# A change to a kernel

A Trainium2 kernel in Tile for eight cores. Each change is traced through the code before it is run; then its result is given, and at the end why.

## The inputs

From the reference program:

~~~python
kernel_name = 'mk_vit_tower_d1_tok_img1024_r4_361add'
~~~

The reference program's inputs, by name, type and shape, before any split over the cores:

~~~text
x: bfloat16 [16, 1, 1024, 256]
L0_tok_W1: bfloat16 [256, 128]
L0_tok_b1: bfloat16 [128]
L0_tok_W2: bfloat16 [128, 1]
L0_tok_b2: bfloat16 [1]
L0_attn_W_k: bfloat16 [256, 256]
L0_attn_W_v: bfloat16 [256, 256]
L0_attn_W_q: bfloat16 [256, 256]
L0_ffn_W1: bfloat16 [8, 1024, 256]
L0_ffn_b1: bfloat16 [8, 1024]
L0_ffn_W2: bfloat16 [8, 256, 1024]
L0_ffn_b2: bfloat16 [8, 256]
~~~

## The kernel

This version passes the check below.

~~~python
import concourse.bass as bass
import concourse.tile as tile
from concourse import mybir
from concourse.libnrt import PhysicalAddress, get_dma_mask_from_physical, logical_to_physical_core_id
from concourse.masks import make_identity
F32 = mybir.dt.float32
BF = mybir.dt.bfloat16
AF = mybir.ActivationFunctionType
OP = mybir.AluOpType
ET = mybir.EngineType
T = 16
D = 256
NH = 16
HW = 1024
def input_shard_spec():
    c = ("core_a", "core_b", "hbm")
    return {
        "x": (None, None, c, None),
        "L0_ffn_W1": (c, None, None),
        "L0_ffn_b1": (c, None),
        "L0_ffn_W2": (c, None, None),
        "L0_ffn_b2": (c, None),
    }
def kernel(tc, ins, outs):
    nc = tc.nc
    x = ins["x"]
    out = outs[0]
    PE, ACT, DVE, POOL = nc.tensor, nc.scalar, nc.vector, nc.gpsimd
    BATCHES = [(0, 2), (2, 4), (4, 6)] + [(u, u + 1) for u in range(6, T)]
    GROUPS = [(u, u + 2) for u in range(0, 8, 2)] + [(u, u + 1) for u in range(8, T)]
    from contextlib import ExitStack
    with ExitStack() as es:
        es.enter_context(nc.allow_low_precision(reason="bf16 state and activations"))
        cp = es.enter_context(tc.sbuf_pool(name="const", bufs=1))
        sp = es.enter_context(tc.sbuf_pool(name="state", bufs=2))
        wp = es.enter_context(tc.sbuf_pool(name="work", bufs=2))
        xs = cp.tile([128, T, D], BF, name="xs")
        xv = x[:, 0, :, :].rearrange("t b d -> b t d")
        wn = cp.tile([128, 3, 2, D], BF, name="wn")
        w1 = cp.tile([128, 8, D], BF, name="w1")
        w2 = cp.tile([128, 2, 1024], BF, name="w2")
        b1 = cp.tile([128, 8], BF, name="b1")
        b2 = cp.tile([128, D], BF, name="b2")
        def ldx(eng, i):
            eng.dma_start(out=xs[:, 4 * i:4 * i + 4, :], in_=xv[:, 4 * i:4 * i + 4, :])
        def ldw(eng, i):
            nm = ("L0_attn_W_k", "L0_attn_W_q", "L0_attn_W_v")[i]
            eng.dma_start(out=wn[:, i], in_=ins[nm][:, :].rearrange("(c p) d -> p c d", p=128))
        ident = cp.tile([128, 128], BF, name="ident")
        nident = cp.tile([128, 128], BF, name="nident")
        eps = cp.tile([128, 1], F32, name="eps")
        sel = cp.tile([128, 128], BF, name="sel")
        mhalf = cp.tile([128, 4], F32, name="mhalf")
        scr = cp.tile([128, 1], F32, name="scr")
        wT = cp.tile([128, 2, 3 * D], BF, name="wT")
        xT = cp.tile([128, 2, T * 128], BF, name="xT")
        cdiag = cp.tile([128, 128], BF, name="cdiag")
        coff = cp.tile([128, 128], BF, name="coff")
        dg = cp.tile([128, T, 128], BF, name="dg")
        ev = cp.tile([128, T], F32, name="ev")
        vr = cp.tile([128, T], F32, name="vr")
        sd = cp.tile([128, T], F32, name="sd")
        wr = cp.tile([128, 2, 3 * D], BF, name="wr")
        qs = cp.tile([128, T, D], BF, name="qs")
        kn = cp.tile([128, T, D], BF, name="kn")
        mr = cp.tile([128, 2 * D], BF, name="mr")
        mg = cp.tile([128, 2 * D], BF, name="mg")
        cg = cp.tile([128, D], BF, name="cg")
        mall = cp.tile([128, 8, 2 * D], BF, name="mall")
        call = cp.tile([128, 8, D], BF, name="call")
        ybuf = cp.tile([128, T, D], BF, name="ybuf")
        recv = [cp.tile([128, 7, t1 - t0, D], BF, name=f"recv{t0}") for (t0, t1) in BATCHES]
        hbuf = cp.tile([128, T, D], BF, name="hbuf")
        st = cp.tile([128, T, 6], F32, name="st")
        mv = cp.tile([128, T, 2], F32, name="mv")
        rs = cp.tile([128, T], F32, name="rs")
        ks = cp.tile([128, T, 32], F32, name="ks")
        st2 = cp.tile([128, T, 6], F32, name="st2")
        mv2 = cp.tile([128, T, 2], F32, name="mv2")
        ve2 = cp.tile([128, T], F32, name="ve2")
        rs2 = cp.tile([128, T], F32, name="rs2")
        w2T = cp.tile([128, 8, D], BF, name="w2T")
        kb = cp.tile([128, T, D], BF, name="kb")
        kr = cp.tile([128, T, 32], BF, name="kr")
        groups = [list(range(8))]
        es.enter_context(tc.manual_schedule(engines={ET.PE, ET.Activation, ET.DVE, ET.Pool}))
        POOL.memset(b2[:], 0.0)
        for i in range(2):
            nc.sync.dma_start(out=xs[:, 2 * i:2 * i + 2, :], in_=xv[:, 2 * i:2 * i + 2, :])
        ldw(nc.scalar, 0)
        ldx(nc.scalar, 1)
        ldw(nc.sync, 2)
        ldw(nc.sync, 1)
        ldx(nc.sync, 2)
        ldx(nc.sync, 3)
        nc.sync.dma_start(out=w2[:], in_=ins["L0_ffn_W2"][0].rearrange("(c p) o -> p c o", p=128))
        nc.sync.dma_start(out=w1[:], in_=ins["L0_ffn_W1"][0].rearrange("(c p) d -> p c d", p=128))
        nc.sync.dma_start(out=b1[:], in_=ins["L0_ffn_b1"][0].rearrange("(c p) -> p c", p=128))
        nc.sync.dma_start(out=b2[0:1, :], in_=ins["L0_ffn_b2"][:, :])
        DVE.memset(eps[:], 1e-5)
        ACT.activation(scr[:], eps[:], AF.Sqrt)
        make_identity(nc, ident[:])
        DVE.tensor_scalar(nident[:], ident[:], -1.0, None, OP.mult)
        POOL.memset(coff[:], -1.0 / D)
        DVE.tensor_tensor(cdiag[:], ident[:], coff[:], OP.add)
        POOL.memset(sel[:], 0.0)
        POOL.memset(sel[0:1, :], 1.0)
        POOL.memset(mhalf[:], -0.5)
        POOL.memset(cg[:], 0.0)
        def rstt(b):
            DVE.scalar_tensor_tensor(ks[:, 4 * b:4 * b + 4, :], sd[:, 4 * b:4 * b + 4].unsqueeze(2).broadcast_to([128, 4, 32]), 1e-6, ks[:, 4 * b:4 * b + 4, :], OP.mult, OP.add)
            DVE.tensor_tensor(ks[:, 4 * b:4 * b + 4, :], ks[:, 4 * b:4 * b + 4, :], sd[:, 4 * b:4 * b + 4].unsqueeze(2).broadcast_to([128, 4, 32]), OP.mult)
        def rstt_pool(b):
            k3 = ks[:, 4 * b:4 * b + 4, :]
            POOL.tensor_tensor(k3, k3, sd[:, 4 * b:4 * b + 4].unsqueeze(2).broadcast_to([128, 4, 32]), OP.mult)
            POOL.tensor_tensor(k3, k3, ev[:, 4 * b:4 * b + 4].unsqueeze(2).broadcast_to([128, 4, 32]), OP.add)
        def rrec(b, t0=0, t1=4):
            DVE.reciprocal(kr[:, 4 * b + t0:4 * b + t1, :].rearrange("p t n -> p (t n)"), ks[:, 4 * b + t0:4 * b + t1, :].rearrange("p t n -> p (t n)"))
        def knmul(b, t0=0, t1=4):
            n = t1 - t0
            DVE.tensor_tensor(
                kn[:, 4 * b + t0:4 * b + t1, :].rearrange("p t (c j n) -> p (t c) j n", c=2, j=8),
                kb[:, 4 * b + t0:4 * b + t1, :].rearrange("p t (c j n) -> p (t c) j n", c=2, j=8),
                kr[:, 4 * b + t0:4 * b + t1, :].rearrange("p t (c n) -> p (t c) n", c=2).unsqueeze(2).broadcast_to([128, 2 * n, 8, NH]),
                OP.mult)
        def diag(t, eng):
            if eng is POOL:
                POOL.tensor_tensor(dg[:, t, :], nident[:], vr[:, t:t + 1].broadcast_to([128, 128]), OP.mult)
            elif eng is ACT:
                ACT.activation(dg[:, t, :], nident[:], AF.Copy, scale=vr[:, t:t + 1])
            else:
                DVE.tensor_scalar(dg[:, t, :], nident[:], vr[:, t:t + 1], None, OP.mult)
        p1 = es.enter_context(tc.psum_pool(name="p1", bufs=1))
        def bank(name):
            return p1.tile([128, 512], F32, name=name)
        rot = {"a": 0, "b": 0}
        ROT = {"a": ("A0", "A1", "z"), "b": ("sqp", "qp", "pt", "dps0")}
        def rbank(r):
            rot[r] += 1
            return bank(ROT[r][(rot[r] - 1) % len(ROT[r])])
        def bfv(t):
            return t[:].bitcast(BF)
        if True:
            POOLSQ = (0, 1, 3, 5)
            ACTSQ = (2,)
            pks = {}
            sqs = {}
            wps = {}
            def wtr(m):
                wps[m] = bfv(rbank("a"))[:, 0:512].rearrange("p (a c b) -> p a c b", a=2, c=2)
                for kc in range(2):
                    for c in range(2):
                        PE.transpose(wps[m][:, kc, c, :], wn[:, m, c, kc * 128:(kc + 1) * 128], ident[:])
            def wcp(m, kc, eng):
                o_ = wr[:, kc, m * D:(m + 1) * D].rearrange("p (c j n) -> p c j n", c=2, j=8)
                i_ = wps[m][:, kc].rearrange("p c (n j) -> p c j n", j=8)
                (ACT.copy if eng is ACT else DVE.tensor_copy)(o_, i_)
            def wcen(m):
                p = rbank("b")[:].rearrange("p (a c) -> p a c", a=2)
                for kc in range(2):
                    for k2 in range(2):
                        PE.matmul(p[:, kc, :], (cdiag if k2 == kc else coff)[:], wr[:, k2, m * D:(m + 1) * D], start=k2 == 0, stop=k2 == 1)
                wps[m] = p
            def wfin(m):
                ACT.copy(wT[:, :, m * D:(m + 1) * D], wps[m])
            def m_trans0(nm, u):
                p = bfv(bank(nm)).rearrange("p (u c h i) -> p u c h i", u=2, c=2, h=2)
                for v in range(2):
                    for c in range(2):
                        for hc in range(2):
                            PE.transpose(p[:, v, c, hc, :], w2[:, hc, (2 * (u + v) + c) * 128:(2 * (u + v) + c + 1) * 128], ident[:])
                wps[10 + u] = p
            def m_tcopy(u, eng=None):
                v = u % 2
                (DVE.tensor_copy if eng is DVE else ACT.copy)(w2T[:, 2 * u:2 * u + 2, :].rearrange("p c (h o) -> p c h o", h=2), wps[10 + u - v][:, v])
            def stats(u):
                for t in (2 * u, 2 * u + 1):
                    DVE.bn_stats(st[:, t, :], xs[:, t, :])
            def aggr(u):
                for t in (2 * u, 2 * u + 1):
                    DVE.bn_aggr(mv[:, t, :], st[:, t, :])
            def vareps(a, b):
                DVE.tensor_scalar(vr[:, a:b], mv[:, a:b, 1], 1e-5, None, OP.add)
            def stdv(a, b):
                ACT.activation(sd[:, a:b], vr[:, a:b], AF.Sqrt)
            pts0 = {}
            def xtr(u):
                pts0[u] = bfv(rbank("a"))[:, 0:512].rearrange("p (a c b) -> p a c b", a=2, c=2)
                for i in range(2):
                    for kc in range(2):
                        PE.transpose(pts0[u][:, i, kc, :], xs[:, 2 * u + i, kc * 128:(kc + 1) * 128], ident[:])
            def xcp(u, eng):
                o_ = xT[:, :, 2 * u * 128:(2 * u + 2) * 128].rearrange("p k (i b) -> p i k b", i=2)
                (ACT.copy if eng is ACT else DVE.tensor_copy)(o_, pts0[u])
            def kproj(u):
                pk = rbank("b")[:].rearrange("p (a c) -> p a c", a=2)
                for i in range(2):
                    t = 2 * u + i
                    for kc in range(2):
                        PE.matmul(pk[:, i, :], xT[:, kc, t * 128:(t + 1) * 128], wT[:, kc, 0:D], start=kc == 0, stop=kc == 1)
                pks[u] = pk
            def kcopy(u):
                ACT.copy(kb[:, 2 * u:2 * u + 2, :], pks[u])
                sqs[u] = hbuf[:, 2 * u:2 * u + 2, :]
                kv = kb[:, 2 * u:2 * u + 2, :]
                if u in ACTSQ:
                    ACT.activation(sqs[u], pks[u], AF.Square)
                else:
                    if u in POOLSQ:
                        POOL.tensor_tensor(sqs[u], kv, kv, OP.mult)
            def dsq(u):
                kv = kb[:, 2 * u:2 * u + 2, :]
                DVE.tensor_tensor(sqs[u], kv, kv, OP.mult)
            kps = {}
            def kred(b):
                kp = rbank("a")[:, 0:128]
                for i in range(2):
                    sv = sqs[2 * b + i].rearrange("p t (c j n) -> p j t c n", c=2, j=8)
                    for j in range(8):
                        PE.matmul(kp[:, i * 64:(i + 1) * 64].rearrange("p (t c n) -> p t c n", t=2, c=2), ident[:], sv[:, j], start=j == 0 and i == 0, stop=j == 7, skip_group_check=True)
                kps[b] = kp
            def ksqrt(b):
                ACT.activation(ks[:, 4 * b:4 * b + 4, :].rearrange("p t n -> p (t n)"), kps[b], AF.Sqrt)
            warm = bank("dps1")
            def fill2(n):
                w = bank("A0")
                for i in range(n):
                    PE.matmul(w[:, 0:128], ident[:], nident[:], start=True, stop=True, skip_group_check=True)
            def fill(n):
                for i in range(n):
                    PE.matmul(warm[:, 0:128], ident[:], nident[:], start=True, stop=True, skip_group_check=True)
            fill(14)
            xtr(0)
            stats(0)
            xcp(0, DVE)
            wtr(0)
            wcp(0, 0, ACT)
            wcp(0, 1, DVE)
            xtr(1)
            fill(2)
            xcp(1, DVE)
            wcen(0)
            wfin(0)
            aggr(0)
            xtr(2)
            xcp(2, DVE)
            wtr(2)
            wcp(2, 0, ACT)
            wcp(2, 1, ACT)
            kproj(0)
            kcopy(0)
            stats(1)
            for u in range(1, 8):
                if u == 4:
                    aggr(2)
                    aggr(3)
                if u == 5:
                    aggr(4)
                    aggr(5)
                    vareps(4, 12)
                    DVE.tensor_scalar(ev[:, 4:12], vr[:, 4:12], 1e-6, None, OP.mult)
                if u + 2 < 8:
                    xtr(u + 2)
                    xcp(u + 2, DVE)
                if u == 2:
                    wtr(1)
                    aggr(1)
                    vareps(0, 4)
                if u == 3:
                    wcen(2)
                    wcp(1, 0, ACT)
                    wcp(1, 1, ACT)
                    stdv(0, 4)
                kproj(u)
                kcopy(u)
                if u == 3:
                    wfin(2)
                    kred(0)
                if u == 4:
                    ksqrt(0)
                    wcen(1)
                    stats(5)
                if u == 5:
                    wfin(1)
                    stdv(4, 12)
                    dsq(4)
                    rstt(0)
                    DVE.reciprocal(rs[:, 0:12], sd[:, 0:12])
                if u <= 3:
                    stats(u + 1)
                if u == 4:
                    for t in (1, 2, 3):
                        diag(t, POOL)
                if u == 6:
                    kred(1)
        S = [None, None]
        Q = {}
        dps = {}
        def bj(ap):
            return ap.rearrange("p (j n) -> p j n", j=8).unsqueeze(2).broadcast_to([128, 8, 8, NH])
        def v4(ap):
            return ap.rearrange("p (j i n) -> p j i n", j=8, i=8)
        def vproj(t):
            for h in range(2):
                if t in VSET[1:]:
                    d = dbank[h][:, (t - VSET[0]) * 128:(t - VSET[0] + 1) * 128]
                else:
                    dbank[h] = bank(f"dps{h}")
                    d = dbank[h][:, 0:128]
                for kc in range(2):
                    PE.matmul(d, xT[:, kc, t * 128:(t + 1) * 128], wT[:, kc, 2 * D + h * 128:2 * D + (h + 1) * 128], start=(kc == 0 and t not in VSET[1:]), stop=(kc == 1 and t == 0), skip_group_check=True)
                dps[t, h] = d
        VSET = (1, 2, 3)
        dbank = {}
        qp = {}
        def qproj(t):
            if t % 2 == 0:
                qp[t // 2] = bank("z" if t == 2 else "qp")
            p = qp[t // 2][:, (t % 2) * D:(t % 2 + 1) * D]
            for kc in range(2):
                PE.matmul(p, xT[:, kc, t * 128:(t + 1) * 128], wT[:, kc, D:2 * D], start=kc == 0, stop=kc == 1)
        def qcopy(t):
            p = qp[t // 2][:, (t % 2) * D:(t % 2 + 1) * D]
            if True:
                ACT.activation(qs[:, t, :], p, AF.Copy, scale=rs[:, t:t + 1])
        sqp = {}
        sls = {}
        def qred(t, h, j0=0, j1=8):
            if h == 0 and j0 == 0:
                sqp[t] = bank("qp" if t == T - 1 else "sqp")[:, 0:D]
            for j in range(j0, j1):
                PE.matmul(sqp[t][:, h * 128:(h + 1) * 128], ident[:], Q[t, h][:, j * 128:(j + 1) * 128], start=(h == 0 and j == 0), stop=j == 7, skip_group_check=True)
        def sqv(t):
            return sqp[t].rearrange("p (c i n) -> p c i n", c=2, i=8)
        def silu_a(t):
            sl = wp.tile([128, D], BF, name="sl")
            ACT.activation(sl[:].rearrange("p (c n i) -> p c i n", c=2, i=8), sqv(t), AF.Silu)
            sls[t] = [sl]
        def silu_b(t, eng=None):
            sc = wp.tile([128, D], BF, name="sc")
            (DVE.tensor_copy if eng is DVE else ACT.copy)(sc[:].rearrange("p (c n i) -> p c i n", c=2, i=8), sqv(t))
            sls[t].append(sc)
        def silu(t):
            silu_a(t)
            silu_b(t)
        os_ = {}
        def post_o(t):
            os_[t] = wp.tile([128, D], BF, name="o")
            DVE.tensor_tensor(os_[t][:], sls[t][0][:], sls[t][1][:], OP.mult)
        def post_h(t):
            DVE.tensor_tensor(hbuf[:, t, :], os_[t][:], xs[:, t, :], OP.add)
        def post_s(t):
            DVE.bn_stats(st2[:, t, :], hbuf[:, t, :])
        def post_a(t):
            DVE.bn_aggr(mv2[:, t, :], st2[:, t, :])
        def group_of(t):
            for (a, b) in GROUPS:
                if a <= t < b:
                    return a, b
        def post_v(t):
            a, b = group_of(t)
            if t == b - 1:
                DVE.tensor_scalar(ve2[:, a:b], mv2[:, a:b, 1], 1e-5, None, OP.add)
                power(a, b)
        def power(a, b):
            POOL.tensor_tensor(rs2[:, a:b], ve2[:, a:b], mhalf[:, 0:b - a], OP.pow)
        def power4(b):
            POOL.tensor_tensor(rs[:, 4 * b:4 * b + 4], vr[:, 4 * b:4 * b + 4], mhalf[:], OP.pow)
        hns = {}
        pts = {}
        hTs = {}
        zs = {}
        def hnorm(t, eng):
            hn = wp.tile([128, 128], BF, name="hn", bufs=4)
            if eng is POOL:
                POOL.tensor_tensor(hn[:], ident[:], rs2[:, t:t + 1].broadcast_to([128, 128]), OP.mult)
            elif eng is DVE:
                DVE.tensor_scalar(hn[:], ident[:], rs2[:, t:t + 1], None, OP.mult)
            else:
                ACT.activation(hn[:], ident[:], AF.Copy, scale=rs2[:, t:t + 1])
            hns[t] = hn
        def htrans(us, nm="pt"):
            pt = bank(nm)[:].rearrange("p (a k b) -> p a k b", a=2, k=2)
            for i, u in enumerate(us):
                for kc in range(2):
                    PE.matmul(pt[:, i, kc, :], hbuf[:, u, kc * 128:(kc + 1) * 128], hns[u][:], start=(i == 0 and kc == 0), stop=True, skip_group_check=True)
            pts[us[0]] = pt
        def hcopy(us, eng=None):
            n = len(us)
            hT = wp.tile([128, 2, 2, 128], BF, name="hT")
            (DVE.tensor_copy if eng is DVE else ACT.copy)(hT[:, 0:n], pts[us[0]][:, 0:n])
            for i, u in enumerate(us):
                hTs[u] = hT[:, i]
        def zpre(us, zb):
            n = len(us)
            PE.matmul(zb[:, 0:n * D], ident[:], hbuf[:, us[0]:us[0] + n, :].rearrange("p t d -> p (t d)"), start=True, stop=False, skip_group_check=True)
            for i, u in enumerate(us):
                PE.matmul(zb[:, i * D:(i + 1) * D], sel[:], call[:, u // 2, :], start=False, stop=False, skip_group_check=True)
        def zpost(u, z):
            for kc in range(2):
                PE.matmul(z, hTs[u][:, kc, :], mall[:, u // 2, kc * D:(kc + 1) * D], start=False, stop=kc == 1, skip_group_check=True)
        def zmm(us, nm="z"):
            zb = bank(nm)
            zpre(us, zb)
            for i, u in enumerate(us):
                zpost(u, zb[:, i * D:(i + 1) * D])
            zs[us[0]] = zb
        def ycopy(us, eng=None):
            n = len(us)
            (DVE.tensor_copy if eng is DVE else ACT.copy)(ybuf[:, us[0]:us[0] + n, :].rearrange("p t d -> p (t d)"), zs[us[0]][:, 0:n * D])
        rts = {}
        hcs = {}
        def rawt(u, nm):
            rts[u] = bfv(bank(nm))[:, 0:256].rearrange("p (k b) -> p k b", k=2)
            for kc in range(2):
                PE.transpose(rts[u][:, kc, :], hbuf[:, u, kc * 128:(kc + 1) * 128], ident[:])
        def rawcopy(u):
            hT = wp.tile([128, 2, 2, 128], BF, name="hT")
            ACT.copy(hT[:, 0], rts[u])
            hTs[u] = hT[:, 0]
        def rawpre(u, nm):
            zs[u] = bank(nm)
            zpre([u], zs[u])
        def rawhc(u):
            hcs[u] = wp.tile([128, D], F32, name="hc")
            ACT.copy(hcs[u][:], zs[u][:, 0:D])
        def rawpost(u):
            zpost(u, zs[u][:, D:2 * D])
        def rawy(u):
            DVE.scalar_tensor_tensor(ybuf[:, u, :], zs[u][:, D:2 * D], rs2[:, u:u + 1], hcs[u][:], OP.mult, OP.add)
        P = {}
        U = {}
        dd = {}
        A = {}
        def mulP(t, h):
            P[h] = wp.tile([128, HW], BF, name=f"P{h}", bufs=1)
            for c in range(2):
                r = slice(c * 512, (c + 1) * 512)
                k = kn[:, t, h * 128 + c * 64:h * 128 + (c + 1) * 64].rearrange("p (j n) -> p j n", j=4).unsqueeze(2).broadcast_to([128, 4, 8, NH])
                DVE.tensor_tensor(P[h][:, r].rearrange("p (j i n) -> p j i n", j=4, i=8), S[h][:, r].rearrange("p (j i n) -> p j i n", j=4, i=8), k, OP.mult)
        def red(t, h):
            for j in range(8):
                PE.matmul(dps[t, h], dg[:, t, :], P[h][:, j * 128:(j + 1) * 128], start=False, stop=j == 7, skip_group_check=True)
        def delta(t, h):
            dd[h] = wp.tile([128, 128], BF, name=f"d{h}")
            if t == 0:
                DVE.tensor_copy(dd[h][:], dps[t, h])
            else:
                ACT.copy(dd[h][:], dps[t, h])
        def mulU(t, h):
            U[h] = wp.tile([128, HW], BF, name=f"U{h}")
            DVE.tensor_tensor(
                v4(U[h][:]), dd[h][:].rearrange("p (i n) -> p i n", i=8).unsqueeze(1).broadcast_to([128, 8, 8, NH]),
                bj(kn[:, t, h * 128:(h + 1) * 128]), OP.mult)
        def addS():
            for c in range(2):
                A[0, c] = bank(f"A{c}")
                PE.matmul(A[0, c][:], ident[:], S[0][:, c * 512:(c + 1) * 512], start=True, stop=False)
        def addU():
            for c in range(2):
                PE.matmul(A[0, c][:], ident[:], U[0][:, c * 512:(c + 1) * 512], start=False, stop=True)
        def addV():
            A[1] = wp.tile([128, HW], BF, name="A1")
            DVE.tensor_tensor(A[1][:], S[1][:], U[1][:], OP.add)
        def tanh(t, h):
            Sn = sp.tile([128, HW], BF, name=f"S{h}", bufs=3)
            if t == 0:
                ACT.activation(Sn[:], U[h][:], AF.Tanh)
            elif h == 0:
                for c in range(2):
                    ACT.activation(Sn[:, c * 512:(c + 1) * 512], A[0, c][:], AF.Tanh)
            else:
                for c in range(2):
                    ACT.activation(Sn[:, c * 512:(c + 1) * 512], A[1][:, c * 512:(c + 1) * 512], AF.Tanh)
            S[h] = Ss[t, h] = Sn
        Ss = {}
        def mulQ(t, h, eng, j0=0, j1=8):
            if (t, h) not in Q:
                Q[t, h] = wp.tile([128, HW], BF, name=f"Q{h}", bufs=3)
            k = qs[:, t, h * 128 + j0 * 16:h * 128 + j1 * 16].rearrange("p (j n) -> p j n", n=NH).unsqueeze(2).broadcast_to([128, j1 - j0, 8, NH])
            r = slice(j0 * 128, j1 * 128)
            eng.tensor_tensor(Q[t, h][:, r].rearrange("p (j i n) -> p j i n", i=8, n=NH), Ss[t, h][:, r].rearrange("p (j i n) -> p j i n", i=8, n=NH), k, OP.mult)
        mp = {}
        def m_mm(hc, c0, c1):
            if hc not in mp:
                mp.setdefault("m", bank("z") if "m" not in mp else mp["m"])
                mp[hc] = mp["m"][:, hc * D:(hc + 1) * D]
            for c in range(c0, c1):
                PE.matmul(mp[hc], w1[:, c, hc * 128:(hc + 1) * 128], w2T[:, c, :], start=(c == 0 and hc == 0), stop=c == 7, skip_group_check=True)
        def m_copy():
            ACT.copy(mr[:], mp["m"][:])
        def m_cen():
            mp["c"] = bank("z")
            for kc in range(2):
                for k2 in range(2):
                    PE.matmul(mp["c"][:, kc * D:(kc + 1) * D], (cdiag if k2 == kc else coff)[:], mr[:, k2 * D:(k2 + 1) * D], start=k2 == 0, stop=k2 == 1)
        def m_fin():
            ACT.copy(mg[:], mp["c"][:])
        def m_bias(c0, c1):
            if c0 == 0:
                mp["b"] = bank("pt")[:, 0:D]
            for c in range(c0, c1):
                if c < 8:
                    PE.matmul(mp["b"], b1[:, c:c + 1].broadcast_to([128, 128]), w2T[:, c, :], start=c == 0, stop=False)
                else:
                    PE.matmul(mp["b"], sel[:], b2[:], start=False, stop=True)
        def m_bhi():
            ACT.copy(cg[0:1, :], mp["b"][0:1, :])
        with tc.collective(replica_groups=groups, shared_outs=[mall[:], call[:]] + [rv[:] for rv in recv], sems=3 + len(BATCHES)) as cc:
            def m_send(i):
                dst, src = ((mall, mg), (call, cg))[i]
                cc.remote_dma_broadcast_einops(dst[:], src[:], remote_sem=cc.sems[i], repeat="R p f -> S p R f")
                cc.wait_inc(cc.sems[i], 16, acquire=[dst[:]])
            def send(bi):
                t0, t1 = BATCHES[bi]
                sem = cc.sems[2 + bi]
                for arm in tc.SwitchCoreId([ET.Pool, ET.SP], n=256):
                    rank = arm.logical % 8
                    node = arm.node_id_4
                    base = arm.logical - rank
                    phys = [logical_to_physical_core_id(base + r, node) for r in range(8)]
                    if rank != 0:
                        dst = PhysicalAddress.from_phys(phys[0])
                        cc.remote_dma(
                            recv[bi][:, rank - 1], ybuf[:, t0:t1, :], remote_sem=sem,
                            pid=dst.pnc, routing_id=dst.rid, local_sem=cc.sems[2 + len(BATCHES)],
                            dma_engine_mask=get_dma_mask_from_physical(phys[rank], phys[0]))
                        if bi == len(BATCHES) - 1:
                            n = bin(get_dma_mask_from_physical(phys[rank], phys[0])).count("1")
                            cc.wait_inc(
                                cc.sems[2 + len(BATCHES)], n * len(BATCHES), acquire_for_writing=[ybuf[:]],
                                block_collective=True)
                    else:
                        ov = out[t0:t1].rearrange("t b d -> b t d")
                        nc.sync.dma_start(out=ov[0:128], in_=ybuf[:, t0:t1, :])
                        inc = sum(bin(get_dma_mask_from_physical(phys[r], phys[0])).count("1") for r in range(1, 8))
                        cc.wait_inc(sem, inc, acquire=[recv[bi][:]])
                        for t in range(t0, t1):
                            nc.sync.dma_start(out=out[t, 128:].rearrange("(r p) d -> p r d", p=128), in_=recv[bi][:, :, t - t0, :])
            done = [0]
            QDVE = ()
            QSPL = range(9, 14)
            def do_y(us, eng=None):
                ycopy(us, eng)
                sends(us)
            def sends(us):
                for u in us:
                    if u == BATCHES[done[0]][1] - 1:
                        send(done[0])
                        done[0] += 1
            def hstep(u):
                return u + 5 if u <= 7 else u + 4
            def m_all(f, *a):
                return lambda: f(*a)
            PRE_ACT = {
                1: [m_all(qcopy, 1), m_all(qcopy, 2)],
                2: [m_all(m_tcopy, 3)],
                3: [m_all(m_copy)],
                5: [m_all(m_fin)],
            }
            EARLY_ACT = {
                1: [m_all(qcopy, 3), m_all(m_tcopy, 2)],
                5: [m_all(m_bhi)],
            }
            EARLY_X1 = {
                2: [m_all(m_mm, 0, 0, 4)],
                3: [m_all(m_mm, 0, 4, 8), m_all(m_mm, 1, 4, 8)],
                4: [m_all(m_cen)],
                5: [m_all(m_bias, 4, 9)],
            }
            EARLY_X2 = {
                2: [m_all(m_mm, 1, 0, 4)],
                4: [m_all(m_bias, 0, 4)],
            }
            def stat1(t):
                DVE.bn_stats(st[:, t, :], xs[:, t, :])
            def stat_end():
                for u in (6, 7):
                    aggr(u)
                DVE.tensor_scalar(vr[:, 12:16], mv[:, 12:16, 1], 1e-5, None, OP.add)
            def sd3():
                DVE.tensor_tensor(sd[:, 12:16], vr[:, 12:16], rs[:, 12:16], OP.mult)
            EXTRA = {
                1: [m_all(m_tcopy, 0, DVE), m_all(m_tcopy, 1, DVE), m_all(rrec, 1, 0, 2)],
                2: [m_all(rrec, 1, 2, 4), m_all(stat1, 12), m_all(stat1, 13)],
                3: [m_all(knmul, 1)],
                4: [m_all(stat1, 14), m_all(stat1, 15), m_all(stat_end)],
                5: [m_all(rrec, 2, 0, 2)],
                6: [m_all(rrec, 2, 2, 4), m_all(sd3)],
                7: [m_all(knmul, 2), m_all(rstt, 3)],
                8: [m_all(rrec, 3)],
                9: [m_all(knmul, 3)],
            }
            ADIAG = {4: 11, 7: 12, 8: 13, 9: 14, 10: 15}
            dsq(6)
            vproj(0)
            qproj(0)
            ksqrt(1)
            rrec(0, 0, 1)
            dsq(7)
            rstt_pool(1)
            qcopy(0)
            kred(2)
            kred(3)
            ksqrt(2)
            ksqrt(3)
            qproj(1)
            rrec(0, 1, 4)
            knmul(0, 0, 1)
            rstt_pool(2)
            for t in range(4, 11):
                diag(t, POOL)
            m_trans0("sqp", 0)
            m_trans0("pt", 2)
            for u in VSET:
                vproj(u)
            qproj(2)
            qproj(3)
            for t in range(T):
                last = t == T - 1
                hns_t, hcs_t, zs_t = [[u for u in range(T) if hstep(u) == t - d] for d in (0, 1, 2)]
                if t > 0:
                    mulP(t, 0)
                    red(t, 0)
                if t >= 3:
                    post_s(t - 3)
                if hcs_t:
                    htrans(hcs_t)
                if zs_t:
                    for i, u in enumerate(zs_t):
                        zpost(u, zs[zs_t[0]][:, i * D:(i + 1) * D])
                if 3 <= t and not last:
                    qproj(t + 1)
                for f in EARLY_X1.get(t, ()):
                    f()
                if t > 0:
                    mulP(t, 1)
                    red(t, 1)
                    addS()
                for f in EARLY_X2.get(t, ()):
                    f()
                if t == 0:
                    ACT.activation(scr[:], eps[:], AF.Silu)
                delta(t, 0)
                if t >= 2:
                    silu(t - 2)
                if hcs_t:
                    hcopy(hcs_t)
                for u in hns_t:
                    hnorm(u, ACT)
                for f in PRE_ACT.get(t, ()):
                    f()
                delta(t, 1)
                if zs_t:
                    ycopy(zs_t)
                    if not last:
                        sends(zs_t)
                if 3 <= t and not last:
                    qcopy(t + 1)
                if t - 1 in QSPL:
                    mulQ(t - 1, 1, DVE, 7, 8)
                for f in EXTRA.get(t, ()):
                    f()
                mulU(t, 0)
                if t >= 3:
                    post_a(t - 3)
                if t >= 2:
                    post_o(t - 2)
                if t >= 3:
                    post_v(t - 3)
                if last:
                    sends(zs_t)
                    hnorm(12, POOL)
                    mulQ(14, 1, POOL, 0, 4)
                    mulQ(14, 1, DVE, 4, 8)
                mulU(t, 1)
                if t >= 2:
                    post_h(t - 2)
                if t > 0:
                    addU()
                    addV()
                if t == 0:
                    knmul(0, 1, 4)
                for f in EARLY_ACT.get(t, ()):
                    f()
                if t in ADIAG:
                    diag(ADIAG[t], ACT)
                tanh(t, 0)
                if last:
                    zmm(hcs_t)
                    ycopy(hcs_t)
                    htrans([11, 12])
                    pts[12] = pts[11][:, 1:2]
                    hcopy([11])
                tanh(t, 1)
                if t in (5, 6):
                    m_send(t - 5)
                if t == 4:
                    power4(3)
                if not last:
                    mulQ(t, 0, POOL)
                    if t in QSPL:
                        mulQ(t, 1, POOL, 0, 7)
                    elif t not in QDVE and t != 14:
                        mulQ(t, 1, POOL)
                if t + 1 < T and t + 1 not in VSET:
                    vproj(t + 1)
                if t == 0:
                    pass
                if 1 <= t and not last:
                    qred(t - 1, 0)
                    qred(t - 1, 1)
                if hcs_t and not last:
                    zs[hcs_t[0]] = bank("z")
                    zpre(hcs_t, zs[hcs_t[0]])
            def post_o_direct(t):
                os_[t] = wp.tile([128, D], BF, name="o")
                DVE.tensor_tensor(
                    os_[t][:].rearrange("p (c n i) -> p c i n", c=2, i=8),
                    sls[t][0][:].rearrange("p (c n i) -> p c i n", c=2, i=8), sqv(t), OP.mult)
            qred(14, 0)
            mulQ(15, 0, DVE, 0, 4)
            mulQ(15, 0, POOL, 4, 8)
            sends([10])
            zs[11] = bank("dps0")
            zpre([11], zs[11])
            zpost(11, zs[11][:, 0:D])
            qred(14, 1)
            post_s(13)
            hcopy([12], DVE)
            post_a(13)
            ycopy([11])
            silu_a(14)
            mulQ(15, 1, DVE, 0, 4)
            post_v(13)
            mulQ(15, 1, DVE, 4, 8)
            sends([11])
            zs[12] = bank("dps1")
            zpre([12], zs[12])
            zpost(12, zs[12][:, 0:D])
            rawt(13, "A1")
            do_y([12])
            rawcopy(13)
            qred(15, 0)
            qred(15, 1)
            rawpre(13, "A0")
            rawpost(13)
            post_o_direct(14)
            post_h(14)
            rawt(14, "pt")
            rawpre(14, "z")
            post_s(14)
            silu_a(15)
            rawhc(13)
            rawcopy(14)
            rawpost(14)
            rawhc(14)
            post_a(14)
            post_v(14)
            post_o_direct(15)
            rawy(13)
            sends([13])
            post_h(15)
            rawt(15, "A1")
            rawpre(15, "dps0")
            post_s(15)
            rawcopy(15)
            rawpost(15)
            rawhc(15)
            post_a(15)
            post_v(15)
            rawy(14)
            sends([14])
            rawy(15)
            sends([15])
~~~

## The check

Each version is built for the chip and then run in the instruction-level simulator with its race detector on. The run must end, and the outputs must be finite and agree with the reference within bounds. A version can fail by a data race, a semaphore race, a deadlock, NaN or inf, wrong values, a read of memory that it has not written, or a refusal by the build. The simulator fills memory that was never written with NaN and refuses most reads of bytes that still belong to an earlier tile. Tile gives a tile its slot at its first write; tiles of one tag take their slots in the order in which the code first writes them, while other ready work may be reordered; a deadlock over slots is found when the kernel is built.

## Change 1, to the kernel above

~~~diff
--- before.py
+++ after.py
@@ -327,7 +327,7 @@
         sls = {}
         def qred(t, h, j0=0, j1=8):
             if h == 0 and j0 == 0:
-                sqp[t] = bank("qp" if t == T - 1 else "sqp")[:, 0:D]
+                sqp[t] = bank("qp" if t in (0, T - 1) else "sqp")[:, 0:D]
             for j in range(j0, j1):
                 PE.matmul(sqp[t][:, h * 128:(h + 1) * 128], ident[:], Q[t, h][:, j * 128:(j + 1) * 128], start=(h == 0 and j == 0), stop=j == 7, skip_group_check=True)
         def sqv(t):
@@ -481,12 +481,12 @@
             r = slice(j0 * 128, j1 * 128)
             eng.tensor_tensor(Q[t, h][:, r].rearrange("p (j i n) -> p j i n", i=8, n=NH), Ss[t, h][:, r].rearrange("p (j i n) -> p j i n", i=8, n=NH), k, OP.mult)
         mp = {}
-        def m_mm(hc, c0, c1):
+        def m_mm(hc, cs):
             if hc not in mp:
                 mp.setdefault("m", bank("z") if "m" not in mp else mp["m"])
                 mp[hc] = mp["m"][:, hc * D:(hc + 1) * D]
-            for c in range(c0, c1):
-                PE.matmul(mp[hc], w1[:, c, hc * 128:(hc + 1) * 128], w2T[:, c, :], start=(c == 0 and hc == 0), stop=c == 7, skip_group_check=True)
+            for c in cs:
+                PE.matmul(mp[hc], w1[:, c, hc * 128:(hc + 1) * 128], w2T[:, c, :], start=(c == 4 and hc == 0), stop=c == 3, skip_group_check=True)
         def m_copy():
             ACT.copy(mr[:], mp["m"][:])
         def m_cen():
@@ -554,22 +554,23 @@
                 return lambda: f(*a)
             PRE_ACT = {
                 1: [m_all(qcopy, 1), m_all(qcopy, 2)],
-                2: [m_all(m_tcopy, 3)],
+                2: [m_all(m_tcopy, 0)],
                 3: [m_all(m_copy)],
                 5: [m_all(m_fin)],
             }
             EARLY_ACT = {
                 1: [m_all(qcopy, 3), m_all(m_tcopy, 2)],
+                2: [m_all(m_tcopy, 3), m_all(m_tcopy, 1)],
                 5: [m_all(m_bhi)],
             }
             EARLY_X1 = {
-                2: [m_all(m_mm, 0, 0, 4)],
-                3: [m_all(m_mm, 0, 4, 8), m_all(m_mm, 1, 4, 8)],
+                3: [m_all(m_mm, 0, (6, 7, 0, 1)), m_all(m_mm, 1, (6, 7, 0, 1))],
                 4: [m_all(m_cen)],
                 5: [m_all(m_bias, 4, 9)],
             }
             EARLY_X2 = {
-                2: [m_all(m_mm, 1, 0, 4)],
+                2: [m_all(m_mm, 0, (4, 5)), m_all(m_mm, 1, (4, 5))],
+                3: [m_all(m_mm, 0, (2, 3)), m_all(m_mm, 1, (2, 3))],
                 4: [m_all(m_bias, 0, 4)],
             }
             def stat1(t):
@@ -581,8 +582,8 @@
             def sd3():
                 DVE.tensor_tensor(sd[:, 12:16], vr[:, 12:16], rs[:, 12:16], OP.mult)
             EXTRA = {
-                1: [m_all(m_tcopy, 0, DVE), m_all(m_tcopy, 1, DVE), m_all(rrec, 1, 0, 2)],
-                2: [m_all(rrec, 1, 2, 4), m_all(stat1, 12), m_all(stat1, 13)],
+                1: [m_all(rrec, 1, 0, 2), m_all(stat1, 12)],
+                2: [m_all(rrec, 1, 2, 4), m_all(stat1, 13)],
                 3: [m_all(knmul, 1)],
                 4: [m_all(stat1, 14), m_all(stat1, 15), m_all(stat_end)],
                 5: [m_all(rrec, 2, 0, 2)],
~~~

### Trace

1. The diff, hunk by hunk.
 - `qred`: `sqp[0]` moves from PSUM tag `sqp` to tag `qp`; t = 15 already used `qp`.
 - `m_mm`: takes a tuple of chunks; `start` moves from c = 0 to c = 4 (hc = 0 only), `stop` from c = 7 to c = 3. Touches bank `z`, `w1`, `w2T`.
 - `PRE_ACT[2]`: `m_tcopy(3)` becomes `m_tcopy(0)`.
 - `EARLY_ACT[2]`: new, `m_tcopy(3)` then `m_tcopy(1)`.
 - `EARLY_X1` and `EARLY_X2` at t = 2 and 3: the `m_mm` calls are regrouped.
 - `EXTRA[1]`: loses the two DVE `m_tcopy` calls and gains `stat1(12)`; `EXTRA[2]` loses `stat1(12)`.

2. Tag `qp`, one slot (`bufs=1`). Its tiles from the prologue's end, in code order:
 - `qp[0]`, written by `qproj(0)` and `qproj(1)`; `qproj(2)` takes `"z" if t == 2`, and `qproj(3)` shares that tile.
 - new: `sqp[0]`, first written by `qred(0, 0)` at the end of t = 1.
 - `qp[2]`, first written by `qproj(4)`, called at t = 3 through `if 3 <= t and not last: qproj(t + 1)`.
 Is `qp[0]` still to be read when `sqp[0]` is written? Its readers are `qcopy(0)` in the prologue and `qcopy(1)` in `PRE_ACT[1]`. Both come before the t = 1 `qred`. `qcopy(1)` on ACT needs `qproj(1)` and `rs`, neither of which follows `qred(0)`. So PE can wait for it without a cycle.

3. Is `sqp[0]` free when `qproj(4)` takes the slot? Its readers are `silu_a(0)` and `silu_b(0)`, through `if t >= 2: silu(t - 2)` at t = 2. No `post_o_direct` touches t = 0; that function is called for 14 and 15 only. The ACT reads at t = 2 need the sixteen `qred(0)` matmuls, issued at t = 1, and wp slots for `sl` and `sc`. PE's `qproj(4)` at t = 3 waits for them, while they wait for nothing at t = 3. The slot order `qp[0]`, `sqp[0]`, `qp[2]` has no late access.

4. Accumulation in `sqp[0]`: `start=(h == 0 and j == 0)` clears the bank's bits. The h = 1 half, columns 128:256, then finds clear bits and overwrites at j = 0, as the Trainium skill's PSUM page describes for disjoint columns of one bank. Old `qp[0]` bits in the full bank are cleared by that first matmul. No other group starts in this bank before `qproj(4)`.

5. Tag `sqp`. `m_trans0("sqp", 0)` fills `wps[10]`. The next tile of that tag was `sqp[0]` at t = 1; it is now `sqp[1]`, first written by `qred(1, 0)` at the end of t = 2. Readers of `wps[10]` are `m_tcopy(0)` (`wps[10][:, 0]`, `PRE_ACT[2]`) and `m_tcopy(1)` (index 10 + 1 − 1, half 1, `EARLY_ACT[2]`). Does either follow the `qred(1)` call? In the body for t = 2 the order is `PRE_ACT`, `mulU`, `EARLY_ACT`, `tanh`, then `qred(t - 1, 0)`. Both precede it. With the old `qred` tag this delay would have put `sqp[0]` in front of its reads; the first hunk removes exactly that.

6. Tag `pt`: `wps[12]` is read by `m_tcopy(2)` at t = 1 and by `m_tcopy(3)`, now slightly later in t = 2. The next `pt` tile is `m_bias(0, 4)` in `EARLY_X2[4]`; the first `htrans` is at t = 6, since `hstep(0)` is 5. The tag remains safe.

7. Which writes supply each `w2T` chunk? `m_tcopy(u)` writes `w2T[:, 2u:2u+2]`.
 - `EARLY_X2[2]` reads chunks 4, 5: written by `m_tcopy(2)` in `EARLY_ACT[1]`.
 - `EARLY_X1[3]` reads 6, 7, 0, 1: written by `m_tcopy(3)` and `m_tcopy(0)` during t = 2.
 - `EARLY_X2[3]` reads 2, 3: written by `m_tcopy(1)` in `EARLY_ACT[2]`.
 Every read follows its write in trace order, so Tile sees a normal read after write. `m_bias` first reads `w2T` at t = 4, when all eight chunks exist.

8. The `z` accumulation. The first call is `m_mm(0, (4, 5))` at t = 2, whose c = 4 matmul has `start` true and clears the bank. `m_mm(1, (4, 5))` has `start` false, but columns 256:512 have clear bits, so c = 4 overwrites and c = 5 adds. At t = 3 both halves add 6, 7, 0, 1 and then 2, 3. The union is 0 to 7, each once per half. Could a missing start leave stale data for hc = 1? The preceding hc = 0 start covers the same bank and all 128 partitions, and matmuls complete in program order on TensorE. Summation order changes only rounding of fp32 sums.

9. Does something else use `z` during that span? Its previous tile is `qp[1]`, read by `qcopy(2)` and `qcopy(3)`, both at t = 1. The next is `mp["c"]` in `EARLY_X1[4]`. `bank("z")` is evaluated once, because the second half finds `"m"` in `mp`. No start lands there between.

10. `m_copy` reads the whole bank in `PRE_ACT[3]`. Does it come ahead of the last chunks? `EARLY_X2` runs after `addS()` and before `delta(t, 0)`, and `PRE_ACT` follows later still. The c = 3 matmuls are therefore traced first and the copy waits on them.

11. Queue cycles. ACT at t = 2 runs silu(0), `m_tcopy(0)`, `delta(2, 1)`, `m_tcopy(3)`, `m_tcopy(1)`, tanh. The copies need only prologue transposes. PE at t = 3 waits on them, and they wait on nothing at t = 3. `qred(1)` on PE waits on `m_tcopy(1)`, which sits behind `delta(2, 1)`; that needs `red(2, 1)`, earlier on PE. No cycle appears.

12. Operands: `m_tcopy(0)` and `(1)` become `ACT.copy` from PSUM bf16 to SBUF bf16. ScalarE may read PSUM at any dtype with element alignment, and the output is in SBUF, so the narrow PSUM write hazard is not touched. The source and destination shapes are [128, 2, 2, 128] on both sides.

13. `stat1(12)` reads `xs[:, 12]`, loaded by `ldx(nc.sync, 3)`, and writes `st[:, 12]`. The earlier `stats` calls cover u = 0 to 5, or tokens 0 to 11; `stat_end` at t = 4 consumes 12 to 15. All four statistics still precede it. `m_mm` has no caller left with the old three integers.

14. Weighing: the riskiest access is `qred(0)` in the `qp` bank between `qproj(1)` and `qproj(4)`. It closes on `qcopy(1)` in `PRE_ACT[1]` before it, and `silu(t - 2)` at t = 2 before the t = 3 `qproj(t + 1)`. The delayed `wps[10]` reads close before `qred(1)`. No fault was found, so the forecast is a pass.

Verdict before the run: it passes the check (chance of passing: 95 in 100).

### Result

The version passed the check.

## Why change 1 passed

A near version deadlocked:

~~~text
concourse.bass_interp.DeadlockException: Deadlock detected!
Tile sqp_593 (needed by I-594, InstMatmult from kernel.py::332) is waiting for a slot of tag 'sqp' (without tag= or offset=, a tile's tag is its name) of pool 'p1' (bufs=1); all of that tag's slots are held by sqp_484.
If the tiles on a line above must be live at the same time, raise bufs= for their tag or give some of them another tag.
Core 0, ins I-595, InstMatmult from kernel.py::332 deadlocked waiting for instruction I-594, InstMatmult from kernel.py::332 to start in instruction I-595
[cut]
~~~

From that version to this one:

~~~diff
--- before.py
+++ after.py
@@ -328,5 +328,5 @@
         def qred(t, h, j0=0, j1=8):
             if h == 0 and j0 == 0:
-                sqp[t] = bank("qp" if t == T - 1 else "sqp")[:, 0:D]
+                sqp[t] = bank("qp" if t in (0, T - 1) else "sqp")[:, 0:D]
             for j in range(j0, j1):
                 PE.matmul(sqp[t][:, h * 128:(h + 1) * 128], ident[:], Q[t, h][:, j * 128:(j + 1) * 128], start=(h == 0 and j == 0), stop=j == 7, skip_group_check=True)
@@ -565,10 +565,11 @@
             }
             EARLY_X1 = {
-                3: [m_all(m_mm, 0, (6, 7, 2, 3)), m_all(m_mm, 1, (6, 7, 2, 3))],
+                3: [m_all(m_mm, 0, (6, 7, 0, 1)), m_all(m_mm, 1, (6, 7, 0, 1))],
                 4: [m_all(m_cen)],
                 5: [m_all(m_bias, 4, 9)],
             }
             EARLY_X2 = {
-                2: [m_all(m_mm, 0, (4, 5, 0, 1)), m_all(m_mm, 1, (4, 5, 0, 1))],
+                2: [m_all(m_mm, 0, (4, 5)), m_all(m_mm, 1, (4, 5))],
+                3: [m_all(m_mm, 0, (2, 3)), m_all(m_mm, 1, (2, 3))],
                 4: [m_all(m_bias, 0, 4)],
             }
~~~

The tightest place is the PSUM tag `sqp`, which has one slot. `m_trans0("sqp", 0)` fills it, and its reads by `m_tcopy(0)` and `m_tcopy(1)` now sit on ACT at t = 2, in `PRE_ACT` and `EARLY_ACT`. What keeps this right is `bank("qp" if t in (0, T - 1) else "sqp")`: the next tile of tag `sqp` becomes `sqp[1]`, first written by `qred(1, 0)` at the end of t = 2. By then PE has already issued `red(2, 0)` and `red(2, 1)`, on which the ACT queue depends.

The near version shows the alternative. Without 0 in that tuple, `qred(0, 0)` at the end of t = 1 needs the slot. The message says `sqp_593`, needed by the matmul of line 332 (the `PE.matmul` in `qred`), waits for `sqp_484`; in the code's order of first writes these are `sqp[0]` and the tile of `m_trans0`. PE stops at I-594, so `red(2, 0)` and the matmuls of `qred(0)` never run. ACT then stops at `delta(2, 0)`, ahead of `silu(0)` and `m_tcopy(0)`, and the slot is never freed. The regrouped `m_mm` lines do not touch this tag; they remove a separate fault, a read of `w2T` chunks 0 and 1 at t = 2 that the code places before `m_tcopy(0)` writes them.

The deciding rule comes from the message and the code: with `bufs=1`, a tile's first write waits until the previous tile of its tag is released, so where `tc.manual_schedule` fixes the order of both engines, as here for PE and ACT, that tile's last read must not stand behind an instruction that needs work which follows the write on the writer's queue.

On a chip. No chip run of this version is shown, and a pass in the simulator leaves that open.

The trace in hindsight. The forecast was right. Step 5 decided it: it named the delayed reads of `wps[10]`, the order `PRE_ACT`, `EARLY_ACT`, `qred`, and what the old tag would have caused. Step 11 completed it by showing that `m_tcopy(1)` waits behind `delta(2, 1)` for `red(2, 1)`, which PE issues before `qred(1)`. Steps 2 and 3 closed the borrowed `qp` slot. Step 11's list of the ACT queue at t = 2 is incomplete: `delta(2, 0)` comes first, ahead of `silu(0)`. It needs `red(2, 0)`, which PE also issues before `qred(1)`, so the conclusion stands. The pass settles the doubts about slot cycles and about `w2T` being read after it is written.

To carry over. When the readers of a one-slot PSUM tile are moved later, find the next first write in that tag and check that nothing ahead of those readers on their engine's queue needs work that comes after that write on the writer's queue. If the new tile borrows another tag, check that tag's readers before and after it in the same way.
